# DLRM tower: which embedding units take the Vector-engine block transpose, which rounds GpSimd pre-adds, and the order of the TensorE tail

A Trainium2 kernel in raw Bass, reviewed for correctness before it was run.

## The reference

~~~python
import numpy as np
import jax
import jax.numpy as jnp
def _softmax(x, axis=-1):
    return jax.nn.softmax(x, axis=axis)
def _gelu(x):
    return jax.nn.gelu(x, approximate=True)
def _silu(x):
    return jax.nn.silu(x)
def _sigmoid(x):
    return jax.nn.sigmoid(x)
def _layernorm(x, axis=-1, eps=1e-05):
    m = jnp.mean(x, axis=axis, keepdims=True)
    v = jnp.var(x, axis=axis, keepdims=True)
    return (x - m) / jnp.sqrt(v + eps)
def _scatter_add(tgt, idx, src, axis=0):
    return tgt.at[idx].add(src)
def _segment_sum(src, seg, n):
    return jax.ops.segment_sum(src, seg, n)
kernel_name = 'mk_dlrm_tower_d1_rec_r8_2623c5'
def setup_inputs(seed: int=0):
    np.random.seed(seed)
    _w = jnp.asarray
    def _rec_inputs():
        import jax
        import jax.numpy as jnp
        _tk = jax.random.key(seed)
        dense_ctx = jax.random.normal(jax.random.fold_in(_tk, 190), (512, 16), jnp.float32)
        ids = jnp.stack([jax.random.randint(jax.random.fold_in(_tk, 200 + f), (512,), 0, v, jnp.int32) for f, v in enumerate([125000, 12500, 1000, 1000, 1000, 125000, 1250, 12500, 1250, 12500, 12500, 125000, 1000, 12500, 1250, 12500, 1250, 1000, 1250, 1250, 1250, 1250, 1250, 1250, 1000, 1250, 12500, 1000, 1000, 1000, 1250, 1250, 1000, 1000, 1000, 1000, 1000, 1000, 1250, 1250])], axis=1)
        tbl_0 = 0.05 * jax.random.normal(jax.random.fold_in(_tk, 500 + 0), (125000, 64), jnp.float32)
        tbl_1 = 0.05 * jax.random.normal(jax.random.fold_in(_tk, 500 + 1), (12500, 64), jnp.float32)
        tbl_2 = 0.05 * jax.random.normal(jax.random.fold_in(_tk, 500 + 2), (1000, 64), jnp.float32)
        tbl_3 = 0.05 * jax.random.normal(jax.random.fold_in(_tk, 500 + 3), (1000, 64), jnp.float32)
        tbl_4 = 0.05 * jax.random.normal(jax.random.fold_in(_tk, 500 + 4), (1000, 64), jnp.float32)
        tbl_5 = 0.05 * jax.random.normal(jax.random.fold_in(_tk, 500 + 5), (125000, 64), jnp.float32)
        tbl_6 = 0.05 * jax.random.normal(jax.random.fold_in(_tk, 500 + 6), (1250, 64), jnp.float32)
        tbl_7 = 0.05 * jax.random.normal(jax.random.fold_in(_tk, 500 + 7), (12500, 64), jnp.float32)
        tbl_8 = 0.05 * jax.random.normal(jax.random.fold_in(_tk, 500 + 8), (1250, 64), jnp.float32)
        tbl_9 = 0.05 * jax.random.normal(jax.random.fold_in(_tk, 500 + 9), (12500, 64), jnp.float32)
        tbl_10 = 0.05 * jax.random.normal(jax.random.fold_in(_tk, 500 + 10), (12500, 64), jnp.float32)
        tbl_11 = 0.05 * jax.random.normal(jax.random.fold_in(_tk, 500 + 11), (125000, 64), jnp.float32)
        tbl_12 = 0.05 * jax.random.normal(jax.random.fold_in(_tk, 500 + 12), (1000, 64), jnp.float32)
        tbl_13 = 0.05 * jax.random.normal(jax.random.fold_in(_tk, 500 + 13), (12500, 64), jnp.float32)
        tbl_14 = 0.05 * jax.random.normal(jax.random.fold_in(_tk, 500 + 14), (1250, 64), jnp.float32)
        tbl_15 = 0.05 * jax.random.normal(jax.random.fold_in(_tk, 500 + 15), (12500, 64), jnp.float32)
        tbl_16 = 0.05 * jax.random.normal(jax.random.fold_in(_tk, 500 + 16), (1250, 64), jnp.float32)
        tbl_17 = 0.05 * jax.random.normal(jax.random.fold_in(_tk, 500 + 17), (1000, 64), jnp.float32)
        tbl_18 = 0.05 * jax.random.normal(jax.random.fold_in(_tk, 500 + 18), (1250, 64), jnp.float32)
        tbl_19 = 0.05 * jax.random.normal(jax.random.fold_in(_tk, 500 + 19), (1250, 64), jnp.float32)
        tbl_20 = 0.05 * jax.random.normal(jax.random.fold_in(_tk, 500 + 20), (1250, 64), jnp.float32)
        tbl_21 = 0.05 * jax.random.normal(jax.random.fold_in(_tk, 500 + 21), (1250, 64), jnp.float32)
        tbl_22 = 0.05 * jax.random.normal(jax.random.fold_in(_tk, 500 + 22), (1250, 64), jnp.float32)
        tbl_23 = 0.05 * jax.random.normal(jax.random.fold_in(_tk, 500 + 23), (1250, 64), jnp.float32)
        tbl_24 = 0.05 * jax.random.normal(jax.random.fold_in(_tk, 500 + 24), (1000, 64), jnp.float32)
        tbl_25 = 0.05 * jax.random.normal(jax.random.fold_in(_tk, 500 + 25), (1250, 64), jnp.float32)
        tbl_26 = 0.05 * jax.random.normal(jax.random.fold_in(_tk, 500 + 26), (12500, 64), jnp.float32)
        tbl_27 = 0.05 * jax.random.normal(jax.random.fold_in(_tk, 500 + 27), (1000, 64), jnp.float32)
        tbl_28 = 0.05 * jax.random.normal(jax.random.fold_in(_tk, 500 + 28), (1000, 64), jnp.float32)
        tbl_29 = 0.05 * jax.random.normal(jax.random.fold_in(_tk, 500 + 29), (1000, 64), jnp.float32)
        tbl_30 = 0.05 * jax.random.normal(jax.random.fold_in(_tk, 500 + 30), (1250, 64), jnp.float32)
        tbl_31 = 0.05 * jax.random.normal(jax.random.fold_in(_tk, 500 + 31), (1250, 64), jnp.float32)
        tbl_32 = 0.05 * jax.random.normal(jax.random.fold_in(_tk, 500 + 32), (1000, 64), jnp.float32)
        tbl_33 = 0.05 * jax.random.normal(jax.random.fold_in(_tk, 500 + 33), (1000, 64), jnp.float32)
        tbl_34 = 0.05 * jax.random.normal(jax.random.fold_in(_tk, 500 + 34), (1000, 64), jnp.float32)
        tbl_35 = 0.05 * jax.random.normal(jax.random.fold_in(_tk, 500 + 35), (1000, 64), jnp.float32)
        tbl_36 = 0.05 * jax.random.normal(jax.random.fold_in(_tk, 500 + 36), (1000, 64), jnp.float32)
        tbl_37 = 0.05 * jax.random.normal(jax.random.fold_in(_tk, 500 + 37), (1000, 64), jnp.float32)
        tbl_38 = 0.05 * jax.random.normal(jax.random.fold_in(_tk, 500 + 38), (1250, 64), jnp.float32)
        tbl_39 = 0.05 * jax.random.normal(jax.random.fold_in(_tk, 500 + 39), (1250, 64), jnp.float32)
        _rk = jax.random.fold_in(_tk, 7)
        W_top1 = 0.0354441 * jax.random.normal(jax.random.fold_in(_tk, 801), (796, 512), jnp.float32)
        W_top2 = 0.0441942 * jax.random.normal(jax.random.fold_in(_tk, 802), (512, 256), jnp.float32)
        W_top3 = 0.0625 * jax.random.normal(jax.random.fold_in(_tk, 803), (256, 1), jnp.float32)
        b_top1 = jnp.zeros((512,), jnp.float32)
        b_top2 = jnp.zeros((256,), jnp.float32)
        return (dense_ctx, ids, tbl_0, tbl_1, tbl_2, tbl_3, tbl_4, tbl_5, tbl_6, tbl_7, tbl_8, tbl_9, tbl_10, tbl_11, tbl_12, tbl_13, tbl_14, tbl_15, tbl_16, tbl_17, tbl_18, tbl_19, tbl_20, tbl_21, tbl_22, tbl_23, tbl_24, tbl_25, tbl_26, tbl_27, tbl_28, tbl_29, tbl_30, tbl_31, tbl_32, tbl_33, tbl_34, tbl_35, tbl_36, tbl_37, tbl_38, tbl_39, W_top1, b_top1, W_top2, b_top2, W_top3)
    dense_ctx, ids, tbl_0, tbl_1, tbl_2, tbl_3, tbl_4, tbl_5, tbl_6, tbl_7, tbl_8, tbl_9, tbl_10, tbl_11, tbl_12, tbl_13, tbl_14, tbl_15, tbl_16, tbl_17, tbl_18, tbl_19, tbl_20, tbl_21, tbl_22, tbl_23, tbl_24, tbl_25, tbl_26, tbl_27, tbl_28, tbl_29, tbl_30, tbl_31, tbl_32, tbl_33, tbl_34, tbl_35, tbl_36, tbl_37, tbl_38, tbl_39, W_top1, b_top1, W_top2, b_top2, W_top3 = _rec_inputs()
    def _L0_rec_setup():
        import jax, jax.numpy as jnp
        import numpy as np
        def _pair_indices(num_fields):
            i_idx, j_idx = np.triu_indices(num_fields, k=1)
            return (jnp.asarray(i_idx), jnp.asarray(j_idx))
        key = jax.random.key(seed)
        k1, k2 = jax.random.split(key)
        B, F, D = (256, 40, 64)
        P = F * (F - 1) // 2
        x = jax.random.normal(k1, (B, F, D), dtype=jnp.float32)
        W = jax.random.normal(k2, (P, D, D), dtype=jnp.float32) * (1.0 / np.sqrt(D))
        return {'x': x, 'W': W}
    _L0_rec_all = _L0_rec_setup()
    _L0_rec_in = {k: v for k, v in _L0_rec_all.items() if k in ('W',)}
    del _L0_rec_all
    return {'dense_ctx': dense_ctx, 'ids': ids, 'tbl_0': tbl_0, 'tbl_1': tbl_1, 'tbl_2': tbl_2, 'tbl_3': tbl_3, 'tbl_4': tbl_4, 'tbl_5': tbl_5, 'tbl_6': tbl_6, 'tbl_7': tbl_7, 'tbl_8': tbl_8, 'tbl_9': tbl_9, 'tbl_10': tbl_10, 'tbl_11': tbl_11, 'tbl_12': tbl_12, 'tbl_13': tbl_13, 'tbl_14': tbl_14, 'tbl_15': tbl_15, 'tbl_16': tbl_16, 'tbl_17': tbl_17, 'tbl_18': tbl_18, 'tbl_19': tbl_19, 'tbl_20': tbl_20, 'tbl_21': tbl_21, 'tbl_22': tbl_22, 'tbl_23': tbl_23, 'tbl_24': tbl_24, 'tbl_25': tbl_25, 'tbl_26': tbl_26, 'tbl_27': tbl_27, 'tbl_28': tbl_28, 'tbl_29': tbl_29, 'tbl_30': tbl_30, 'tbl_31': tbl_31, 'tbl_32': tbl_32, 'tbl_33': tbl_33, 'tbl_34': tbl_34, 'tbl_35': tbl_35, 'tbl_36': tbl_36, 'tbl_37': tbl_37, 'tbl_38': tbl_38, 'tbl_39': tbl_39, 'W_top1': W_top1, 'b_top1': b_top1, 'W_top2': W_top2, 'b_top2': b_top2, 'W_top3': W_top3, 'L0_rec_W': _L0_rec_in['W']}
def reference(dense_ctx, ids, tbl_0, tbl_1, tbl_2, tbl_3, tbl_4, tbl_5, tbl_6, tbl_7, tbl_8, tbl_9, tbl_10, tbl_11, tbl_12, tbl_13, tbl_14, tbl_15, tbl_16, tbl_17, tbl_18, tbl_19, tbl_20, tbl_21, tbl_22, tbl_23, tbl_24, tbl_25, tbl_26, tbl_27, tbl_28, tbl_29, tbl_30, tbl_31, tbl_32, tbl_33, tbl_34, tbl_35, tbl_36, tbl_37, tbl_38, tbl_39, W_top1, b_top1, W_top2, b_top2, W_top3, L0_rec_W):
    import jax
    import jax.numpy as jnp
    def _L0_rec_ref(x, W):
        import jax, jax.numpy as jnp
        import numpy as np
        def _pair_indices(num_fields):
            i_idx, j_idx = np.triu_indices(num_fields, k=1)
            return (jnp.asarray(i_idx), jnp.asarray(j_idx))
        B, F, D = x.shape
        i_idx, j_idx = _pair_indices(F)
        vi = x[:, i_idx, :]
        vj = x[:, j_idx, :]
        viW = jnp.einsum('bpd,pde->bpe', vi, W)
        out = jnp.einsum('bpe,bpe->bp', viW, vj)
        return out
    e = jnp.stack([tbl_0[ids[:, 0]], tbl_1[ids[:, 1]], tbl_2[ids[:, 2]], tbl_3[ids[:, 3]], tbl_4[ids[:, 4]], tbl_5[ids[:, 5]], tbl_6[ids[:, 6]], tbl_7[ids[:, 7]], tbl_8[ids[:, 8]], tbl_9[ids[:, 9]], tbl_10[ids[:, 10]], tbl_11[ids[:, 11]], tbl_12[ids[:, 12]], tbl_13[ids[:, 13]], tbl_14[ids[:, 14]], tbl_15[ids[:, 15]], tbl_16[ids[:, 16]], tbl_17[ids[:, 17]], tbl_18[ids[:, 18]], tbl_19[ids[:, 19]], tbl_20[ids[:, 20]], tbl_21[ids[:, 21]], tbl_22[ids[:, 22]], tbl_23[ids[:, 23]], tbl_24[ids[:, 24]], tbl_25[ids[:, 25]], tbl_26[ids[:, 26]], tbl_27[ids[:, 27]], tbl_28[ids[:, 28]], tbl_29[ids[:, 29]], tbl_30[ids[:, 30]], tbl_31[ids[:, 31]], tbl_32[ids[:, 32]], tbl_33[ids[:, 33]], tbl_34[ids[:, 34]], tbl_35[ids[:, 35]], tbl_36[ids[:, 36]], tbl_37[ids[:, 37]], tbl_38[ids[:, 38]], tbl_39[ids[:, 39]]], axis=1)
    z = _L0_rec_ref(e, L0_rec_W)
    z = z.reshape(z.shape[0], -1)
    h = jnp.concatenate([z, dense_ctx], axis=1)
    h = jnp.maximum(h @ W_top1 + b_top1, 0.0)
    h = jnp.maximum(h @ W_top2 + b_top2, 0.0)
    y = h @ W_top3
    return y
_drawn_inputs = setup_inputs
def setup_inputs(seed=0):
    import zlib
    import numpy as np
    out = dict(_drawn_inputs(seed))
    spreads = {'b_top1': (0.0, 0.1), 'b_top2': (0.0, 0.1)}
    factors = {}
    for name, (base, spread) in spreads.items():
        noise = np.random.default_rng([zlib.crc32(name.encode()), seed]).standard_normal(out[name].shape)
        drawn = base * np.exp(spread * noise) if base else spread * noise
        out[name] = jnp.asarray(drawn.astype(out[name].dtype))
    for name, factor in factors.items():
        out[name] = (out[name] * factor).astype(out[name].dtype)
    return out
~~~

## The kernel before

This version passed the check below.

~~~python
from contextlib import ExitStack
import concourse.bass as bass
from concourse import mybir
F32 = mybir.dt.float32
I32 = mybir.dt.int32
I16 = mybir.dt.int16
BF16 = mybir.dt.bfloat16
ALU = mybir.AluOpType
ACT = mybir.ActivationFunctionType
ROWS = 128
BANK = 512
FIELDS = 40
DIM = 64
BATCH = 512
DENSE = 16
CHUNKS = BATCH // ROWS
UNITS = FIELDS // 2
QUAD = 32
ROUND = 4
DUO_SLOTS = 3
PROD_ROUNDS = 4
PROD_SLOTS = PROD_ROUNDS * ROUND
LAG = 2
GATHER_SLOTS = 6
W_SLOTS = 8
PAIRED = 14
QUADS = (UNITS - PAIRED) // 2
BLOCK_ROUNDS = QUAD // 4
GATHER_LEAD = 8
FOLDED = range(11, 18)
GATHERED_FIRST = 24
def pair_index(i, j):
    return i * FIELDS - i * (i + 1) // 2 + (j - i - 1)
HOT_FIELDS = [2, 3, 4, 12, 17, 24, 27, 28]
HOT_UNITS = len(HOT_FIELDS) // 2
LANES = 128
WARM_UP = 8
PARTS = 3
FIELD_ORDER = HOT_FIELDS + [f for f in range(FIELDS) if f not in HOT_FIELDS]
def fields_of(u):
    return FIELD_ORDER[2 * u], FIELD_ORDER[2 * u + 1]
class Plan:
    def __init__(self):
        pairs = []
        for u in range(PAIRED):
            pairs += [("pair", k, u) for k in range(u - u % 2)]
            if u % 4 == 3:
                pairs += self.mixed(u)
        full = len(pairs) // ROUND
        self.rounds = [pairs[i * ROUND:(i + 1) * ROUND] for i in range(full)]
        self.quad_start = []
        inside = pairs[full * ROUND:]
        for c in range(QUADS):
            u = PAIRED + 2 * c
            self.quad_start.append(len(self.rounds))
            if u % 4 == 2:
                inside += self.mixed(u + 1)
            if len(inside) == ROUND:
                self.rounds.append(inside)
                inside = []
            for k in range(0, u, 2):
                self.rounds.append([("low", k, c), ("low", k + 1, c), ("high", k, c), ("high", k + 1, c)])
        if inside:
            self.rounds.append(inside)
        assert all(len(r) == ROUND for r in self.rounds[:-1])
        self.duos = [d for r in self.rounds for d in r]
        self.blocks = -(-len(self.rounds) // BLOCK_ROUNDS)
        assert len(self.rounds) == BLOCK_ROUNDS * (self.blocks - 1) + 1 and ROUND * 4 + DENSE == QUAD
        self.gather_after = self.gather_times()
        self.added = []
        for r in range(self.quad_start[0] + 2, len(self.rounds)):
            if self.is_quad(r) and self.gather_after[-1] <= ROUND * (r + 1):
                self.added.append(r)
    def gather_times(self):
        parts = 2 * CHUNKS
        after = [0] * GATHERED_FIRST + list(range(1, parts * (UNITS - HOT_UNITS) - GATHERED_FIRST + 1))
        for u in range(HOT_UNITS + GATHERED_FIRST // parts, UNITS):
            assert after[parts * (u + 1 - HOT_UNITS) - 1] + GATHER_LEAD <= self.transposed_at(u)
        for u in range(HOT_UNITS + GATHER_SLOTS, UNITS):
            assert after[parts * (u - HOT_UNITS)] > self.transposed_at(u - GATHER_SLOTS)
        return after
    def mixed(self, u):
        return [(f"mix{n}", u - 3, u) for n in range(3)]
    def by_pe(self, u):
        return len([v for v in range(HOT_UNITS, u + 1) if v not in FOLDED])
    def is_quad(self, r):
        return self.rounds[r][0][0] == "low"
    def first_round(self, u):
        if u >= PAIRED:
            return self.quad_start[(u - PAIRED) // 2]
        return next(d for d, duo in enumerate(self.duos) if u in duo[1:]) // ROUND
    def transposed_at(self, u):
        if u <= HOT_UNITS:
            return 0
        if u >= FOLDED.start:
            gathered = 2 * CHUNKS * (u + 1 - HOT_UNITS) - GATHERED_FIRST + GATHER_LEAD
            return max(ROUND * -(-gathered // ROUND), self.transposed_at(u - 1) // ROUND * ROUND + ROUND)
        return next(d for d, duo in enumerate(self.duos) if u in duo[1:])
    def tile_pairs(self, d, half):
        kind, k, c = self.duos[d]
        if kind.startswith("mix"):
            row, columns = self.mixture(kind, k)[half]
            return tuple((fields_of(row)[half], fields_of(unit)[field], slice(0, DIM)) for unit, field in columns)
        i = fields_of(k)[half]
        if kind == "pair":
            return tuple((i, j, slice(0, DIM)) for j in fields_of(c))
        part = slice(0, DIM // 2) if kind == "low" else slice(DIM // 2, DIM)
        u = PAIRED + 2 * c
        return tuple((i, j, part) for j in fields_of(u) + fields_of(u + 1))
    def mixture(self, kind, k):
        m = k + 2
        return {
            "mix0": ((k, ((k + 1, 0), (k + 1, 1))), (m, ((m + 1, 0), (m + 1, 1)))),
            "mix1": ((m, ((m, 1), (m + 1, 1))), (k, ((k, 0), (k + 1, 0)))),
            "mix2": ((m + 1, ((m, 0), (m + 1, 1))), (k + 1, ((k, 1), (k + 1, 0)))),
        }[kind]
    def place(self, d, half):
        r, n = divmod(d, ROUND)
        row = 4 * (r % BLOCK_ROUNDS)
        if not self.is_quad(r):
            row += 2 * (n // 2)
        return r // BLOCK_ROUNDS, 2 * (n % 2) + half, row
def dlrm_tower(nc, ids, hot_ids, lane_rows, tables, w1_in, w2_in, head_in, dense_in, w_in, identity, selector, out):
    plan = Plan()
    NBLK = plan.blocks
    H1 = w1_in.shape[2]
    H2 = w2_in.shape[2]
    M1, M2 = H1 // ROWS, H2 // ROWS
    with ExitStack() as ctx:
        def sb(name, shape, dt=F32):
            return ctx.enter_context(nc.sbuf_tensor(name, shape, dt))
        def psum(name, shape):
            return ctx.enter_context(nc.psum_tensor(name, shape, F32))
        def sem(name):
            return ctx.enter_context(nc.semaphore(name))
        ids_sb = sb("ids_sb", [ROWS, CHUNKS, FIELDS], I32)
        ident = sb("ident", [ROWS, ROWS])
        select = sb("select", [ROWS, 2, 2 * QUAD])
        per_lane = lane_rows.shape[1]
        lane_rows_sb = sb("lane_rows_sb", [LANES, per_lane])
        gathered = sb("gathered", [ROWS, GATHER_SLOTS, CHUNKS, 2 * DIM])
        x = sb("x", [ROWS, UNITS, BATCH])
        x_mix = sb("x_mix", [ROWS, 4, BATCH])
        x_quad = sb("x_quad", [ROWS, 2 * QUADS, BATCH])
        x_fold = sb("x_fold", [ROWS, 2, CHUNKS, 2 * DIM])
        w = sb("w", [ROWS, W_SLOTS, ROUND, ROWS])
        prod = sb("prod", [ROWS, PROD_SLOTS, 2, BATCH])
        zT = sb("zT", [ROWS, NBLK, BATCH])
        last_z = sb("last_z", [ROWS, BATCH])
        zeros = last_z[:, :].bitcast(BF16)
        w1 = sb("w1", [ROWS, NBLK, H1])
        w2 = sb("w2", [ROWS, M1, H2])
        head = sb("head", [ROWS, M1 + M2 + M2 * QUAD])
        y_out = sb("y_out", [ROWS, BATCH // 4])
        hot = [prod[:, n // 2, n % 2, :].bitcast(BF16) for n in range(PROD_SLOTS)]
        hot += [x[:, u, :].bitcast(BF16) for u in range(HOT_UNITS, UNITS)]
        hot_tables = [prod[:, PROD_SLOTS - 1 - u, :, :] for u in range(HOT_UNITS)]
        hot_ids_sb = [prod[:, PROD_SLOTS - 1 - HOT_UNITS - u // 2, u % 2, :].bitcast(I16) for u in range(HOT_UNITS)]
        hot_rest = [x_quad[:, 2 * u:2 * u + 2, :] for u in range(QUADS)] + [zT[:, 0:2, :]]
        hot_last = [zT[:, 2 + u, :].bitcast(BF16) for u in range(HOT_UNITS)]
        assert HOT_UNITS * per_lane <= len(hot) and HOT_UNITS <= len(hot_rest) and 2 + HOT_UNITS < NBLK
        h1 = [prod[:, m // 2, m % 2, :] for m in range(M1)]
        h2 = [prod[:, M1 // 2 + m // 2, m % 2, :] for m in range(M2)]
        batch_halves = [slice(0, BATCH // 2), slice(BATCH // 2, BATCH)]
        b1, b2, w3 = head[:, 0:M1], head[:, M1:M1 + M2], head[:, M1 + M2:]
        y_ps = psum("y_ps", [ROWS, DUO_SLOTS, 2, BANK])
        z_ps = psum("z_ps", [ROWS, BANK])
        t_ps = psum("t_ps", [ROWS, BANK])
        hot_ps = [y_ps[:, 2, 0, :], y_ps[:, 2, 1, :], y_ps[:, 1, 0, :], t_ps[:, :]][4 - HOT_UNITS:]
        h1_ps = [t_ps[:, :], y_ps[:, 0, 0, :], y_ps[:, 0, 1, :], y_ps[:, 1, 0, :]]
        h2_ps = [[y_ps[:, 1, 1, :], y_ps[:, 2, 0, :]], h1_ps[0:2]]
        out_ps = y_ps[:, 2, 1, 0:BATCH // 4]
        first_ps = z_ps
        assert M1 == len(h1_ps) and M2 == len(h2_ps[0])
        ids_loaded = sem("ids_loaded")
        ident_loaded = sem("ident_loaded")
        select_loaded = sem("select_loaded")
        head_loaded = sem("head_loaded")
        w1_loaded = sem("w1_loaded")
        dense_loaded = sem("dense_loaded")
        first_half_loaded = sem("first_half_loaded")
        lane_rows_loaded = sem("lane_rows_loaded")
        hot_ids_loaded = [sem(f"hot_ids_loaded{u}") for u in range(HOT_UNITS)]
        hot_tables_loaded = [sem(f"hot_tables_loaded{u}") for u in range(HOT_UNITS)]
        zeros_ready = sem("zeros_ready")
        hot_ready = sem("hot_ready")
        rest_ready = sem("rest_ready")
        last_ready = sem("last_ready")
        hot_picked = sem("hot_picked")
        w_loaded = [sem(f"w_loaded{s}") for s in range(W_SLOTS)]
        unit_gathered = [sem(f"unit_gathered{s}") for s in range(GATHER_SLOTS)]
        unit_transposed = sem("unit_transposed")
        unit_folded = sem("unit_folded")
        x_ready = sem("x_ready")
        quad_ready = sem("quad_ready")
        mix_ready = sem("mix_ready")
        y_ready = sem("y_ready")
        prod_ready = sem("prod_ready")
        added = sem("added")
        summed = sem("summed")
        z_saved = sem("z_saved")
        last_copied = sem("last_copied")
        h1_summed = sem("h1_summed")
        h1_ready = sem("h1_ready")
        h2_summed = sem("h2_summed")
        h2_ready = sem("h2_ready")
        out_summed = sem("out_summed")
        out_ready = sem("out_ready")
        out_stored = sem("out_stored")
        block = ctx.enter_context(nc.Block())
        def upper(numbers):
            return numbers.bitcast(BF16)[:, :, 1::2]
        def copy_last(engine, m):
            for q in range(4):
                at = m * QUAD + ROUND * q
                engine.dma_start(zT[at:at + ROUND, NBLK - 1, :],
                                 last_z[q * QUAD:q * QUAD + ROUND, :]).then_inc(last_copied, 16)
        @block.sync
        def _(sp):
            for u in range(HOT_UNITS):
                sp.dma_start(hot_ids_sb[u],
                             hot_ids[u:u + 1, :].broadcast_to([LANES, 2 * BATCH])).then_inc(hot_ids_loaded[u], 16)
                if u == 0:
                    sp.wait_ge(hot_ids_loaded[0], 16)
            sp.dma_start(ident[:, :], identity).then_inc(ident_loaded, 16)
            for r in range(len(plan.rounds)):
                slot = r % W_SLOTS
                if r == 2:
                    sp.wait_ge(x_ready, 1)
                if r >= W_SLOTS:
                    sp.wait_ge(y_ready, ROUND * (r - W_SLOTS + 1))
                duos = len(plan.rounds[r])
                sp.dma_start(w[:, slot, 0:duos, :],
                             w_in[:, ROUND * r:ROUND * r + duos, :]).then_inc(w_loaded[slot], 16)
            sp.wait_ge(z_saved, NBLK)
            for m in range(M1 // 2):
                copy_last(sp, m)
            sp.wait_ge(out_ready, 1)
            sp.dma_start(out.rearrange("(q b) o -> q (b o)", q=4), y_out[0:ROWS:QUAD, :]).then_inc(out_stored, 16)
            sp.wait_ge(out_stored, 16)
        @block.gpsimd
        def _(pool):
            pool.wait_ge(ids_loaded, 16)
            def gather(g):
                u, part = divmod(g, 2 * CHUNKS)
                s, c = divmod(part, CHUNKS)
                f = fields_of(u)[s]
                slot = u % GATHER_SLOTS
                if part == 0 and u >= HOT_UNITS + GATHER_SLOTS:
                    pool.wait_ge(x_ready, u - GATHER_SLOTS + 1)
                nc.gpsimd.indirect_dma_start(
                    gathered[:, slot, c, s * DIM:(s + 1) * DIM], None, tables[f][:, :],
                    bass.IndirectOffsetOnAxis(ap=ids_sb[:, c, f:f + 1], axis=0),
                ).then_inc(unit_gathered[slot], 16)
            for g in range(2 * CHUNKS * HOT_UNITS, 2 * CHUNKS * UNITS):
                gather(g)
            for r in plan.added:
                for n in range(2):
                    low = (ROUND * r + n) % PROD_SLOTS
                    high = low + 2
                    pool.wait_ge(prod_ready, ROUND * r + n + 3)
                    nc.gpsimd.tensor_tensor(prod[:, low, :, :], prod[:, low, :, :], prod[:, high, :, :],
                                            ALU.add).then_inc(added, 1)
        @block.scalar
        def _(act):
            act.dma_start(lane_rows_sb[:, :], lane_rows).then_inc(lane_rows_loaded, 16)
            act.dma_start(ids_sb[:, :, :], ids).then_inc(ids_loaded, 16)
            half = per_lane // 2 * DIM
            for s, f in enumerate(fields_of(0)):
                act.dma_start(hot_tables[0][:, s, :half], tables[f][:, :half]).then_inc(first_half_loaded, 16)
            for s, f in enumerate(fields_of(0)):
                act.dma_start(hot_tables[0][:, s, half:], tables[f][:, half:]).then_inc(hot_tables_loaded[0], 16)
            act.wait_ge(hot_ids_loaded[0], 16)
            for u in range(1, HOT_UNITS):
                for s, f in enumerate(fields_of(u)):
                    act.dma_start(hot_tables[u][:, s, :], tables[f]).then_inc(hot_tables_loaded[u], 16)
            act.dma_start(select[:, :, :], selector).then_inc(select_loaded, 16)
            act.dma_start(head[:, :], head_in).then_inc(head_loaded, 16)
            for m in range(M1):
                act.dma_start(zT[(m + 1) * QUAD - DENSE:(m + 1) * QUAD, NBLK - 1, :],
                              dense_in).then_inc(dense_loaded, 16)
            def save_x(u):
                if u < HOT_UNITS:
                    act.wait_ge(hot_picked, u + 1)
                    nc.scalar.copy(x[:, u, :], hot_ps[u]).then_inc(x_ready, 1)
                elif u not in FOLDED:
                    act.wait_ge(unit_transposed, plan.by_pe(u))
                    bank = first_ps if u == HOT_UNITS else t_ps
                    nc.scalar.copy(x[:, u, :], bank[:, :]).then_inc(x_ready, 1)
                else:
                    act.wait_ge(unit_folded, u - FOLDED.start + 1)
                    for e in range(ROWS // QUAD):
                        for b in range(ROWS // QUAD):
                            to = x[e * QUAD:(e + 1) * QUAD, u, :].rearrange("e (c b) -> e c b", c=CHUNKS)
                            last = nc.scalar.copy(to[:, :, b * QUAD:(b + 1) * QUAD],
                                                  x_fold[b * QUAD:(b + 1) * QUAD, u % 2, :, e * QUAD:(e + 1) * QUAD])
                    last.then_inc(x_ready, 1)
                if u >= PAIRED:
                    act.wait_ge(x_ready, u + 1)
                    for s in range(2):
                        for h in range(2):
                            n = 2 * (u % 2) + s
                            last = nc.scalar.copy(x_quad[n * QUAD:(n + 1) * QUAD, u - PAIRED - u % 2 + h, :],
                                                  x[s * DIM + h * QUAD:s * DIM + (h + 1) * QUAD, u, :])
                    last.then_inc(quad_ready, 1)
            def save_mixture(k):
                if k:
                    before = next(d for d, duo in enumerate(plan.duos) if duo[0] == "mix2" and duo[1] == k - 4)
                    act.wait_ge(prod_ready, before + 1)
                act.wait_ge(x_ready, k + 4)
                for n, kind in enumerate(("mix1", "mix2")):
                    for half, (_, columns) in enumerate(plan.mixture(kind, k)):
                        for side, (unit, field) in enumerate(columns):
                            copied = nc.scalar.copy(x_mix[side * DIM:(side + 1) * DIM, 2 * n + half, :],
                                                    x[field * DIM:(field + 1) * DIM, unit, :])
                copied.then_inc(mix_ready, 1)
            def save_z(b):
                act.wait_ge(summed, BLOCK_ROUNDS * (b + 1))
                nc.scalar.copy(zT[:, b, :], z_ps[:, :]).then_inc(z_saved, 1)
            for r in range(len(plan.rounds)):
                for d in range(ROUND * r, ROUND * r + len(plan.rounds[r])):
                    for u in range(UNITS):
                        if plan.transposed_at(u) == d:
                            save_x(u)
                            if u % 4 == 3:
                                save_mixture(u - 3)
                if r == 12:
                    act.dma_start(w1[:, :, :], w1_in).then_inc(w1_loaded, 16)
                    act.dma_start(w2[:, :, :], w2_in).then_inc(w1_loaded, 16)
                if (r - LAG) % BLOCK_ROUNDS == BLOCK_ROUNDS - 1 and r >= LAG:
                    save_z((r - LAG) // BLOCK_ROUNDS)
            if (len(plan.rounds) - LAG) // BLOCK_ROUNDS < NBLK - 1:
                save_z(NBLK - 2)
            act.wait_ge(summed, len(plan.rounds))
            nc.scalar.copy(last_z[:, :], z_ps[:, :]).then_inc(z_saved, 1)
            act.wait_ge(z_saved, NBLK)
            for m in range(M1 // 2, M1):
                copy_last(act, m)
            act.wait_ge(head_loaded, 16)
            for m in range(M1):
                act.wait_ge(h1_summed, m + 1)
                nc.scalar.activation(h1[m], h1_ps[m], ACT.Relu, bias=b1[:, m:m + 1]).then_inc(h1_ready, 1)
            for n, part in enumerate(batch_halves):
                for m in range(M2):
                    act.wait_ge(h2_summed, M2 * n + m + 1)
                    nc.scalar.activation(h2[m][:, part], h2_ps[n][m][:, part], ACT.Relu,
                                         bias=b2[:, m:m + 1]).then_inc(h2_ready, 1)
            act.wait_ge(out_summed, 2)
            nc.scalar.copy(y_out[:, :], out_ps).then_inc(out_ready, 1)
        @block.vector
        def _(dve):
            def one_hot(u, chunks):
                dve.wait_ge(hot_ids_loaded[u], 16)
                for q in chunks:
                    nc.vector.tensor_scalar(hot[per_lane * u + q], hot_ids_sb[u], lane_rows_sb[:, q:q + 1], None,
                                            ALU.is_equal).then_inc(hot_ready, 1)
            def split_rest(u):
                dve.wait_ge(hot_tables_loaded[u], 32)
                if u == 0:
                    dve.wait_ge(first_half_loaded, 32)
                nc.vector.tensor_tensor(hot_rest[u], hot_tables[u], upper(hot_tables[u]),
                                        ALU.subtract).then_inc(rest_ready, 1)
            def split_last(u):
                dve.wait_ge(rest_ready, u + 1)
                nc.vector.tensor_tensor(hot_last[u].rearrange("p (s n) -> p s n", s=2), hot_rest[u],
                                        upper(hot_rest[u]), ALU.subtract).then_inc(last_ready, 1)
            nc.vector.memset(zeros[:, :], 0.0).then_inc(zeros_ready, 1)
            dve.wait_ge(lane_rows_loaded, 16)
            every = list(range(per_lane))
            half = per_lane // 2
            one_hot(0, every[:half])
            split_rest(0)
            one_hot(0, every[half:])
            split_last(0)
            for u in range(1, HOT_UNITS):
                early = 3 if u == 1 else 0
                one_hot(u, every[:early])
                split_rest(u)
                one_hot(u, every[early:])
                split_last(u)
            def fold_unit(u):
                turn = (u - HOT_UNITS) // GATHER_SLOTS + 1
                dve.wait_ge(unit_gathered[u % GATHER_SLOTS], 16 * 2 * CHUNKS * turn)
                dve.wait_ge(x_ready, u - 1)
                nc.vector.transpose(x_fold[:, u % 2, :, :],
                                    gathered[:, u % GATHER_SLOTS, :, :]).then_inc(unit_folded, 1)
            have = {"x": 0, "quads": 0}
            for d, (kind, k, c) in enumerate(plan.duos):
                r = d // ROUND
                for u in FOLDED:
                    if plan.transposed_at(u) == d:
                        fold_unit(u)
                if kind in ("low", "high"):
                    if c >= have["quads"]:
                        have["quads"] = c + 1
                        dve.wait_ge(quad_ready, 2 * have["quads"])
                    n = 2 * c if kind == "low" else 2 * c + 1
                    factor = x_quad[:, n:n + 1, :].broadcast_to([ROWS, 2, BATCH])
                else:
                    if c >= have["x"]:
                        have["x"] = c + 1
                        dve.wait_ge(x_ready, have["x"])
                    if kind == "pair":
                        factor = x[:, c:c + 1, :].broadcast_to([ROWS, 2, BATCH])
                    elif kind == "mix0":
                        factor = x[:, k + 1:k + 4:2, :]
                    else:
                        dve.wait_ge(mix_ready, k // 4 + 1)
                        n = 0 if kind == "mix1" else 2
                        factor = x_mix[:, n:n + 2, :]
                dve.wait_ge(y_ready, d + 1)
                if d % ROUND == 0 and r >= PROD_ROUNDS:
                    dve.wait_ge(summed, r - PROD_ROUNDS + 1)
                nc.vector.tensor_tensor(prod[:, d % PROD_SLOTS, :, :], y_ps[:, d % DUO_SLOTS, :, :], factor,
                                        ALU.mult).then_inc(prod_ready, 1)
        @block.tensor
        def _(pe):
            def pick_rows(u, q, part):
                for s in range(2):
                    if part == PARTS - 1:
                        at = s * per_lane * DIM + q * DIM
                        weights = hot_last[u][:, at:at + DIM]
                    else:
                        weights = upper((hot_tables[u], hot_rest[u])[part])[:, s, q * DIM:(q + 1) * DIM]
                    last = nc.tensor.matmul(hot_ps[u][s * DIM:(s + 1) * DIM, :], weights,
                                            hot[per_lane * u + q][:, s * BATCH:(s + 1) * BATCH],
                                            start=q == 0 and part == 0,
                                            stop=q == per_lane - 1 and part == PARTS - 1)
                return last
            def warm_up():
                pe.wait_ge(zeros_ready, 1)
                for _ in range(WARM_UP):
                    nc.tensor.matmul(y_ps[:, 0, 0, :], zeros[:, 0:ROWS], zeros[:, 0:BANK], start=True, stop=True)
            def pick_unit(u):
                half = per_lane // 2
                for q in range(per_lane):
                    if q == 0:
                        pe.wait_ge(hot_tables_loaded[u] if u else first_half_loaded, 32)
                    pe.wait_ge(hot_ready, per_lane * u + q + 1)
                    if u == 0 and q < half:
                        pick_rows(0, q, 0)
                        continue
                    if u == 0 and q == half:
                        pe.wait_ge(hot_tables_loaded[0], 32)
                        pe.wait_ge(rest_ready, 1)
                        for before in range(half):
                            pick_rows(0, before, 1)
                    if q == 0:
                        pe.wait_ge(rest_ready, u + 1)
                    pick_rows(u, q, 0)
                    pick_rows(u, q, 1)
                if u == HOT_UNITS - 1:
                    transpose_unit(HOT_UNITS)
                pe.wait_ge(last_ready, u + 1)
                for q in range(per_lane):
                    last = pick_rows(u, q, 2)
                last.then_inc(hot_picked, 1)
            def transpose_unit(u):
                turn = (u - HOT_UNITS) // GATHER_SLOTS + 1
                if u == HOT_UNITS:
                    pe.wait_ge(ident_loaded, 16)
                pe.wait_ge(unit_gathered[u % GATHER_SLOTS], 16 * 2 * CHUNKS * turn)
                if u == HOT_UNITS:
                    bank = first_ps
                else:
                    bank = t_ps
                    pe.wait_ge(x_ready, u)
                for c in range(CHUNKS):
                    last = nc.tensor.transpose(bank[:, c * ROWS:(c + 1) * ROWS],
                                               gathered[:, u % GATHER_SLOTS, c, :], ident[:, :])
                last.then_inc(unit_transposed, 1)
            have = {"x": 0}
            def interact(d):
                kind, k, c = plan.duos[d]
                r = d // ROUND
                if d % ROUND == 0:
                    pe.wait_ge(w_loaded[r % W_SLOTS], 16 * (r // W_SLOTS + 1))
                units = [row for row, _ in plan.mixture(kind, k)] if kind.startswith("mix") else [k, k]
                need = max(units) + 1
                if d == 1:
                    need = max(need, HOT_UNITS - 1)
                if need > have["x"]:
                    pe.wait_ge(x_ready, need)
                    have["x"] = need
                if d >= DUO_SLOTS:
                    pe.wait_ge(prod_ready, d - DUO_SLOTS + 1)
                for half in range(2):
                    rows = slice(half * DIM, half * DIM + DIM)
                    last = nc.tensor.matmul(y_ps[:, d % DUO_SLOTS, half, :], w[rows, r % W_SLOTS, d % ROUND, :],
                                            x[rows, units[half], :], start=True, stop=True)
                last.then_inc(y_ready, 1)
            def sum_round(r):
                b, _, row = plan.place(ROUND * r, 0)
                quad = plan.is_quad(r)
                if row == 0 and b:
                    pe.wait_ge(z_saved, b)
                closes = row == QUAD - 4 or r == len(plan.rounds) - 1
                if r in plan.added:
                    pe.wait_ge(added, 2 * (plan.added.index(r) + 1))
                    duos = range(ROUND * r, ROUND * r + 2)
                else:
                    duos = range(ROUND * r, ROUND * r + len(plan.rounds[r]))
                    pe.wait_ge(prod_ready, duos[-1] + 1)
                for d in duos:
                    for half in range(2):
                        _, q, row = plan.place(d, half)
                        last = nc.tensor.matmul(z_ps[q * QUAD:(q + 1) * QUAD, :],
                                                select[:, 1 if quad else 0, QUAD - row:2 * QUAD - row],
                                                prod[:, d % PROD_SLOTS, half, :],
                                                start=(r % BLOCK_ROUNDS == 0 and d < ROUND * r + 2),
                                                stop=closes and d >= duos[-1] - 1)
                last.then_inc(summed, 1)
            def layer1(m, blocks, first=False, last=False):
                for b in blocks:
                    rows = slice(m * QUAD, (m + 1) * QUAD) if b == NBLK - 1 else slice(0, ROWS)
                    done = nc.tensor.matmul(h1_ps[m], w1[rows, b, m * ROWS:(m + 1) * ROWS], zT[rows, b, :],
                                            start=first and b == blocks[0], stop=last and b == blocks[-1])
                return done
            warm_up()
            for r in range(len(plan.rounds)):
                for d in range(ROUND * r, ROUND * r + len(plan.rounds[r])):
                    for u in range(UNITS):
                        if plan.transposed_at(u) == d:
                            if u < HOT_UNITS:
                                pick_unit(u)
                            elif u > HOT_UNITS and u not in FOLDED:
                                transpose_unit(u)
                    interact(d)
                if r == LAG:
                    pe.wait_ge(select_loaded, 16)
                if r >= LAG:
                    sum_round(r - LAG)
            sum_round(len(plan.rounds) - LAG)
            pe.wait_ge(w1_loaded, 32)
            full = list(range(NBLK - 1))
            layer1(0, full[:-1], first=True)
            pe.wait_ge(z_saved, NBLK - 1)
            layer1(0, full[-1:])
            for r in range(len(plan.rounds) - LAG + 1, len(plan.rounds)):
                sum_round(r)
            for m in range(1, M1 - 1):
                layer1(m, full, first=True)
            pe.wait_ge(dense_loaded, 16 * M1)
            pe.wait_ge(last_copied, 16 * 4 * M1)
            for m in range(M1 - 1):
                layer1(m, [NBLK - 1], last=True).then_inc(h1_summed, 1)
            layer1(M1 - 1, [NBLK - 1], first=True)
            layer1(M1 - 1, full, last=True).then_inc(h1_summed, 1)
            def layer2(n, m):
                for k in range(M1):
                    if n == 0 and m == 0:
                        pe.wait_ge(h1_ready, k + 1)
                    last = nc.tensor.matmul(h2_ps[n][m][:, batch_halves[n]], w2[:, k, m * ROWS:(m + 1) * ROWS],
                                            h1[k][:, batch_halves[n]], start=(k == 0), stop=(k == M1 - 1))
                last.then_inc(h2_summed, 1)
            def layer3(n):
                for k in range(M2):
                    pe.wait_ge(h2_ready, M2 * n + k + 1)
                    for q in (2 * n, 2 * n + 1):
                        last = nc.tensor.matmul(out_ps[q * QUAD:(q + 1) * QUAD, :], w3[:, k * QUAD:(k + 1) * QUAD],
                                                h2[k][:, q * ROWS:(q + 1) * ROWS],
                                                start=(k == 0), stop=(k == M2 - 1))
                last.then_inc(out_summed, 1)
            layer2(0, 0)
            layer2(0, 1)
            layer2(1, 0)
            pe.wait_ge(head_loaded, 16)
            layer3(0)
            layer2(1, 1)
            layer3(1)
def kernel(**inputs):
    import numpy as np
    import concourse.bacc as bacc
    from concourse.bass_utils import run_bass_kernel_spmd
    plan = Plan()
    identity = np.eye(ROWS, dtype=np.float32)
    selector = np.zeros((ROWS, 2, 2 * QUAD), np.float32)
    for e in range(ROWS):
        selector[e, 0, QUAD + e // DIM] = 1.0
        selector[e, 1, QUAD + e // QUAD] = 1.0
    W = np.asarray(inputs["L0_rec_W"])
    w_rows = np.zeros((ROWS, len(plan.duos), ROWS), np.float32)
    W_top1 = np.asarray(inputs["W_top1"])
    w1_rows = np.zeros((ROWS, plan.blocks, W_top1.shape[1]), np.float32)
    parts = [(m, slice(m * ROWS, (m + 1) * ROWS)) for m in range(W_top1.shape[1] // ROWS)]
    for d in range(len(plan.duos)):
        for half in range(2):
            b, q, row = plan.place(d, half)
            for side, pair in enumerate(plan.tile_pairs(d, half)):
                i, j, part = pair
                p = pair_index(min(i, j), max(i, j))
                n = part.stop - part.start
                w_rows[half * DIM:(half + 1) * DIM, d, side * n:(side + 1) * n] = (W[p] if i < j else W[p].T)[:, part]
                if b < plan.blocks - 1:
                    w1_rows[q * QUAD + row + side, b] = W_top1[p]
                else:
                    for m, columns in parts:
                        w1_rows[m * QUAD + ROUND * q + row + side, b, columns] = W_top1[p, columns]
    pairs = FIELDS * (FIELDS - 1) // 2
    for m, columns in parts:
        w1_rows[(m + 1) * QUAD - DENSE:(m + 1) * QUAD, plan.blocks - 1, columns] = W_top1[pairs:, columns]
    def by_rows(a):
        a = np.asarray(a)
        return a.reshape(-1, ROWS, a.shape[-1] if a.ndim > 1 else 1).transpose(1, 0, 2)
    w2_rows = by_rows(inputs["W_top2"])
    w3_rows = np.zeros((ROWS, w2_rows.shape[2] // ROWS, QUAD), np.float32)
    w3_rows[:, :, 0] = by_rows(inputs["W_top3"])[:, :, 0]
    head = np.concatenate([by_rows(inputs[n])[:, :, 0] for n in ("b_top1", "b_top2")]
                          + [w3_rows.reshape(ROWS, -1)], axis=1)
    nc = bacc.Bacc("TRN2", target_bir_lowering=False, num_devices=1)
    arrays = {}
    def given(name, array):
        array = np.ascontiguousarray(array)
        arrays[name] = array
        return nc.dram_tensor(name, array.shape, mybir.dt.from_np(array.dtype), kind="ExternalInput").ap()
    hot_rows = inputs[f"tbl_{HOT_FIELDS[0]}"].shape[0]
    per_lane = -(-hot_rows // LANES)
    lane_rows = np.arange(LANES * per_lane, dtype=np.float32).reshape(LANES, -1)
    hot_ids = np.ascontiguousarray(np.asarray(inputs["ids"])[:, HOT_FIELDS].T).view(np.int16)[:, ::2]
    hot_ids = hot_ids.reshape(HOT_UNITS, 2 * BATCH)
    assert LANES * per_lane < 2 ** 15
    def table(f):
        rows = np.asarray(inputs[f"tbl_{f}"])
        if f in HOT_FIELDS:
            rows = np.concatenate([rows, np.zeros((LANES * per_lane - len(rows), DIM), np.float32)])
            rows = rows.reshape(LANES, per_lane * DIM)
        return given(f"in_tbl_{f}", rows)
    tables = [table(f) for f in range(FIELDS)]
    ids = given("ids_rows", np.asarray(inputs["ids"]).reshape(CHUNKS, ROWS, FIELDS).transpose(1, 0, 2))
    out = nc.dram_tensor("out_0", (BATCH, 1), F32, kind="ExternalOutput").ap()
    dlrm_tower(nc, ids, given("hot_ids", hot_ids), given("lane_rows", lane_rows), tables, given("w1_rows", w1_rows), given("w2_rows", w2_rows), given("head_rows", head),
               given("dense_rows", np.asarray(inputs["dense_ctx"]).T), given("w_rows", w_rows),
               given("identity", identity), given("selector", selector), out)
    r = run_bass_kernel_spmd(nc, [arrays], core_ids=[0])
    return r.results[0]["out_0"]
~~~

## The change

The change moves the transposes of embedding units 8, 9, 10, 18 and 19 from TensorE to the fold path, which units 11 to 17 already took: 32x32 block transposes on the Vector engine, reassembled by ScalarE copies. GpSimd pre-adds the low and high halves of every quad round, the first one included. At the end, TensorE runs layer-1 matmuls whose inputs are already saved while it waits for the last sums and for the last z block. The aim is to free TensorE time and shorten the tail.

~~~diff
--- before.py
+++ after.py
@@ -26,9 +26,9 @@
 PAIRED = 14
 QUADS = (UNITS - PAIRED) // 2
 BLOCK_ROUNDS = QUAD // 4
 GATHER_LEAD = 8
-FOLDED = range(11, 18)
+FOLDED = range(8, 20)
 GATHERED_FIRST = 24
 def pair_index(i, j):
     return i * FIELDS - i * (i + 1) // 2 + (j - i - 1)
 HOT_FIELDS = [2, 3, 4, 12, 17, 24, 27, 28]
@@ -66,12 +66,9 @@
         self.duos = [d for r in self.rounds for d in r]
         self.blocks = -(-len(self.rounds) // BLOCK_ROUNDS)
         assert len(self.rounds) == BLOCK_ROUNDS * (self.blocks - 1) + 1 and ROUND * 4 + DENSE == QUAD
         self.gather_after = self.gather_times()
-        self.added = []
-        for r in range(self.quad_start[0] + 2, len(self.rounds)):
-            if self.is_quad(r) and self.gather_after[-1] <= ROUND * (r + 1):
-                self.added.append(r)
+        self.added = [r for r in range(self.quad_start[0] + 1, len(self.rounds)) if self.is_quad(r)]
     def gather_times(self):
         parts = 2 * CHUNKS
         after = [0] * GATHERED_FIRST + list(range(1, parts * (UNITS - HOT_UNITS) - GATHERED_FIRST + 1))
         for u in range(HOT_UNITS + GATHERED_FIRST // parts, UNITS):
@@ -529,17 +526,20 @@
                 if r == LAG:
                     pe.wait_ge(select_loaded, 16)
                 if r >= LAG:
                     sum_round(r - LAG)
-            sum_round(len(plan.rounds) - LAG)
             pe.wait_ge(w1_loaded, 32)
             full = list(range(NBLK - 1))
             layer1(0, full[:-1], first=True)
+            sum_round(len(plan.rounds) - LAG)
+            pe.wait_ge(prod_ready, ROUND * (len(plan.rounds) - 1) + 1)
+            layer1(1, full[:1], first=True)
+            for r in range(len(plan.rounds) - LAG + 1, len(plan.rounds)):
+                sum_round(r)
             pe.wait_ge(z_saved, NBLK - 1)
             layer1(0, full[-1:])
-            for r in range(len(plan.rounds) - LAG + 1, len(plan.rounds)):
-                sum_round(r)
-            for m in range(1, M1 - 1):
+            layer1(1, full[1:])
+            for m in range(2, M1 - 1):
                 layer1(m, full, first=True)
             pe.wait_ge(dense_loaded, 16 * M1)
             pe.wait_ge(last_copied, 16 * 4 * M1)
             for m in range(M1 - 1):
~~~

## The check

The check is the build for the chip, then a run in the instruction-level simulator with its race detector on. The run must end, and the outputs must be finite and agree with the reference within bounds. The ways it can end:

A. it passes
B. a data race: two accesses to the same memory (SBUF, PSUM or DRAM) that nothing orders, a PSUM bank conflict among them
C. a semaphore race: a wait that different increments can meet, or an increment or clear that is not ordered with a wait and can change what the wait sees
D. deadlock or hang: instructions wait on each other for ever, whether the build finds the cycle, the simulator stops, or the run times out
E. NaN or inf turns up in an output or on the way
F. wrong values: finite, but they differ from the reference by more than the check allows
G. a read of memory that was never written or still holds another tile's data, or an access out of bounds
H. the build refuses the kernel: no space, an operand or instruction that the hardware rules do not allow, or a check of the builder such as low-precision accumulation
I. the chip stops the program with an error

## The review, before the run

**Plan.** There are 92 paired duos in rounds 0–22. Round 23 is mixed, rounds 24–47 are quads and round 48 has three duos, so there are 49 rounds, 195 duos and `NBLK` = 7. The change does not alter this layout.

**Schedule of folded units.** For u >= 8, `transposed_at` is max(8u-40, previous round + 4). Unit 7 is at 21, so units 8, 9, 10, …, 19 land at 24, 32, 40, …, 112.
- First uses come later: unit 8 at 30, 9 at 38, 10 at 46, unit 14 at 93, and quads at 96, 124 and 156.
- The first assert holds with equality (unit 8: 16+8 <= 24) and unit 7 has 16 <= 21. The second holds with room (unit 14: 57 > 24).

**`unit_transposed` and `unit_folded`.** `by_pe` gives 1..4 for units 4..7, and PE increments four times. DVE folds 12 units, and ScalarE waits for `u - FOLDED.start + 1` = 1..12.

**`x_fold`, two slots.** Fold u waits `dve.wait_ge(x_ready, u - 1)`, so unit u-2 has already been copied out of the same slot. Safe.

**`gathered`, six slots.** The DVE read leads to `unit_folded`, the ScalarE copy, `x_ready`, and `pool.wait_ge(x_ready, u - GATHER_SLOTS + 1)`. The next gather therefore cannot overtake the read, and its increments cannot satisfy an earlier wait of 128*turn.

**`x[:, 8..19]` as one-hot storage.** ScalarE passes `hot_picked` = 4 before any save of unit 4 or later. Safe.

**Cycles among engines.**
- Fold 8 at duo 24 needs only unit 6 saved and a gather that Pool issues at the start.
- `save_z(0)` follows round 9 and needs `summed` 8. Unit 10 comes after it, at duo 40, and is first needed at 46.
- `save_z(2)` after round 25 needs `summed` 24, while fold 18 at 104 needs only unit 16. Fold 19 at 112 needs unit 17, saved in round 24.
- Mixtures wait for products 7, 30, 69 and 96, all earlier than their turn. No cycle found.

**Newly added round 24.** Pool waits for `prod_ready` 99 and 100, which covers duos 96..99, and adds slots 2 and 3 into 0 and 1.
- `place` gives both halves the same quadrant and row.
- PE waits for `added` 2 and sums duos 96 and 97. Each of the four quadrants gets its `start`, as rounds 32 and 40 already did.
- DVE reuses these slots in round 28 after `summed` >= 25.
- The removed gather test was not a dependency: Pool's program still issues every gather first, and the last unit's gathers need only `x_ready` 14.

**Tail, the place deserving least trust.**
- `layer1(0, full[:-1], first=True)` now precedes `sum_round(47)`. It reads zT blocks 0..4; PE already waited for `z_saved` 5 in `sum_round(40)`.
- It writes `t_ps`, whose last ScalarE reader is now unit 7. PE waited for `x_ready` 20 at duo 194.
- `layer1(1, full[:1], first=True)` writes `y_ps[:, 0, 0, :]`. The last reader is the product of duo 192 (192 % 3 = 0). `pe.wait_ge(prod_ready, ROUND * (len(plan.rounds) - 1) + 1)` is 193, exactly that product. Products 193 and 194 use other banks.
- `sum_round(48)` waits for `z_saved` 6, which needs `summed` 48 from `sum_round(47)`, issued before it. No deadlock, and `z_ps` is not overwritten while being copied.
- Layer 1 column 1 gets block 0 with `start`, then blocks 1..5, then block 6 with `stop`. Nothing writes its bank in between. The Trainium skill's PSUM page says a start clears bits over one bank and the written quadrants, so groups open in other banks do not disturb it.
- `layer1(2)` and `layer1(3)` follow `sum_round(48)`, which waited for `prod_ready` 195, so slots 0 and 1 are free. `h1` overwrites prod only after `h1_summed`, later still.

**Layout and numerics.** The fold copies give x[32e+p, 128c+32b+f] = gathered[32b+f, c, 32e+p] for any unit. All moves are fp32. The extra pre-add changes only rounding order.

Chances: A 0.93, B 0.02, C 0.01, D 0.02, E 0.00, F 0.01, G 0.00, H 0.01, I 0.00.

Forecast: A

## The result

The version passed the check. It also gave the right result on a Trainium2 chip.

## An earlier try

An earlier version of this change failed with a data race:

~~~text
PsumBankConflict: PSUM bank conflict (core 0): PE WRITE(y_ps) and the earlier DVE READ(y_ps) both use PSUM bank 0, partitions 0-31, and nothing orders them: the earlier instruction is DVE instruction #246 and engine PE is only synchronized with DVE instructions through #245. Two engines may not access one 2048-byte PSUM bank within the same 32-partition quadrant at the same time, reads included and whether or not their bytes overlap (here partitions 0-127 on DVE and 0-127 on PE): the bank is one single-ported RAM per partition and the hardware does not arbitrate. On trn2 the NEFF runs to completion and NRT reports TRAINIUM_NC_ERROR_TYPE_PSUM_COLLISION (NRT_EXEC_COMPLETED_WITH_ERR, code 1004), a colliding read can return corrupted data and a colliding Activation or DVE write is mostly dropped; measured for every pairing of a PE write, an Activation read or write and a DVE read or write in one block, clean across quadrants and across banks. Order the two with a semaphore wait, or put them on different banks. (neuron-cc's scheduler fences such pairs, in a pass concourse does not run; Tile serializes the accesses to each PSUM bank.)
[cut]
~~~

From that version to this one:

~~~diff
--- before.py
+++ after.py
@@ -531,6 +531,7 @@
             full = list(range(NBLK - 1))
             layer1(0, full[:-1], first=True)
             sum_round(len(plan.rounds) - LAG)
+            pe.wait_ge(prod_ready, ROUND * (len(plan.rounds) - 1) + 1)
             layer1(1, full[:1], first=True)
             for r in range(len(plan.rounds) - LAG + 1, len(plan.rounds)):
                 sum_round(r)
~~~

## Which parts matter

Each of these was run through the same check:

- the change without its part at lines 30 to 30 (from `FOLDED = range(11, 18)`) of the kernel before: passed the check
- the change without its part at lines 70 to 73 (from `self.added = []`) of the kernel before: passed the check
- the change without its part at lines 537 to 541 (from `pe.wait_ge(z_saved, NBLK - 1)`) of the kernel before: deadlocked ("DeadlockException: Deadlock detected! / simulate(): machine quiescent with 11 timeline(s) still parked — deadlock: /   core 0 I-150: parked on SemWait { wait: SyncWait { sync_type: semaphore, id: 144, ant_name: Some("z_saved"), wait_mode: sem_ge_imm, wait_value: Some(7), wait_reg: None }, receive_overhead_ns: 0 }")

## Why

**Why the early layer-1 start is safe.** This is the place that failed in the earlier try.

The new `layer1(1, full[:1], first=True)` writes `y_ps[:, 0, 0, :]`. Its last reader is the DVE product of duo 192, the first duo of round 48 (192 % 3 = 0).

Before that point, PE's own waits reach only product 191:
- `interact(194)` waits for `prod_ready` 194 - 3 + 1 = 192.
- `sum_round(47)` waits for `added`. Pool's second add of round 47 waits for `prod_ready` 188 + 1 + 3 = 192.

Both are one short. `pe.wait_ge(prod_ready, ROUND * (len(plan.rounds) - 1) + 1)` asks for 4 * 48 + 1 = 193, which is that product.

The earlier try lacked only this line. The tool reported "engine PE is only synchronized with DVE instructions through #245" against a read at #246. Counting DVE compute instructions from one gives 1 memset, 32 one-hots, 8 splits and 12 folds, which is 53. The product of duo 192 is then number 246. The numbering convention is not printed, but the count fits. In the kernel before, column 1 of layer 1 came after `sum_round(48)`, which waits for `prod_ready` 195, so no such line was needed.

**The z blocks.** `sum_round(48)` opens block 6 in `z_ps`, and ScalarE may still be copying block 5 when PE reaches it. It now runs ahead of `pe.wait_ge(z_saved, NBLK - 1)`. It is still held by its own `pe.wait_ge(z_saved, b)`, because its row is 0 and b is 6. That needs `summed` 48, so `sum_round(47)` must come earlier on PE, and it does. `layer1(0, full[:-1], first=True)` may move ahead of `sum_round(47)` because it reads blocks 0 to 4 only, and `sum_round(40)` already waited for `z_saved` 5; ScalarE last read its bank `t_ps` for unit 7, and PE waited for `x_ready` 20 at duo 194.

**The run that deadlocked.** By its line numbers, this run kept the deletion of `sum_round(len(plan.rounds) - LAG)` and dropped the block that issues it again. In code order, ScalarE's `save_z(NBLK - 2)` waits for `summed` 48, and PE then waits at `pe.wait_ge(z_saved, NBLK - 1)` with only 47 increments made. SP waits further on for `z_saved` 7, the value the message names. ScalarE's own wait for 7 lies after the `summed` wait that it cannot pass. The run shows that `sum_round(47)` must be issued before PE waits for block 5. It says nothing against the new order itself.

**Folded units.** DVE now folds twelve units through a two-slot `x_fold`. `dve.wait_ge(x_ready, u - 1)` means unit u - 2 has left the slot. A wait one lower would let a fold overwrite a slot still being copied (not run). ScalarE counts `unit_folded` from `FOLDED.start`, and `by_pe` drops to 1..4, matching PE's four transposes. Unit u is scheduled at duo 8u - 40, before each first use.

**Pre-adds.** The new list differs from the old by round 24 alone. Pool's increments of `added` and PE's waits for it both follow the same `plan.added`, so the counts stay matched.

The runs without the new `FOLDED` range and without the new `added` list both passed. Neither part, taken alone, is needed for the tail to be correct.

**Not settled.** No run shows how near the fold schedule is to stalling, or whether the change is faster.

## On a chip

The version also gave the right result on a Trainium2 chip, so the simulator's pass is borne out for that run; this rests on the stated result. The runtime status and any repeated runs are not shown. The Trainium skill, page "PSUM — Partial Sum Buffer", says that near the edge of an overlap a colliding read can return wrong data without the error being raised, so the ordering rests on the wait in the code more than on one good output.

## The review in hindsight

The forecast was right, and the deciding step was counting the tail wait: "`pe.wait_ge(prod_ready, ROUND * (len(plan.rounds) - 1) + 1)` is 193, exactly that product." The review found the last reader of the bank by 192 % 3 = 0 and compared it with the wait's value. That is the access pair on which the earlier try failed.

It also checked that `sum_round(48)` carries its own `z_saved` wait and that `sum_round(47)` is issued before it, which is the point the deadlocked run exercises. Its reading that round 24 is the newly added round is borne out by counting the old conditions: the old range began at round 23 + 2 = 25, and 104 <= 4(r + 1) also first holds at r = 25.

There is no real flaw. It did not spell out that PE's other waits, through `added` and through `interact(194)`, stop at 192. That number would have shown that the line is indispensable and not merely sufficient.

## What to carry to other kernels

When a matmul is moved ahead of other work to fill a wait, find the last access by another engine, read or write, to the PSUM bank it writes, and compute the highest count the writer has already waited for on every path, including paths through a third engine. Here that count was 192 and the bank needed 193; one missing wait made a bank conflict. When a producing step moves, check that it is still issued once and before any wait that depends on it, since the run that lost `sum_round(47)` deadlocked.
